# Activation transposes moved from TensorE to VectorE 32×32 blocks plus SBUF-to-SBUF block moves, with the sync queue put under manual order

A Trainium2 kernel in Tile, reviewed for correctness before it was run.

## The reference

~~~python
import numpy as np
import jax
import jax.numpy as jnp
def _softmax(x, axis=-1):
    return jax.nn.softmax(x, axis=axis)
def _gelu(x):
    return jax.nn.gelu(x, approximate=True)
def _silu(x):
    return jax.nn.silu(x)
def _sigmoid(x):
    return jax.nn.sigmoid(x)
def _layernorm(x, axis=-1, eps=1e-05):
    m = jnp.mean(x, axis=axis, keepdims=True)
    v = jnp.var(x, axis=axis, keepdims=True)
    return (x - m) / jnp.sqrt(v + eps)
def _scatter_add(tgt, idx, src, axis=0):
    return tgt.at[idx].add(src)
def _segment_sum(src, seg, n):
    return jax.ops.segment_sum(src, seg, n)
kernel_name = 'mk_seq_preln_d1_jaxref_r2_9c740d'
def setup_inputs(seed: int=0):
    np.random.seed(seed)
    _w = jnp.asarray
    def _L0_attn_setup():
        import jax, jax.numpy as jnp
        import numpy as np
        D_MODEL, N_HEADS = (512, 16)
        D_H = D_MODEL // N_HEADS
        D_HR = D_H // 2
        D_LATENT = 128
        THETA = 10000.0
        def rope(x, theta=THETA):
            S, d = (x.shape[-2], x.shape[-1])
            inv = theta ** (-jnp.arange(0, d, 2, dtype=jnp.float32) / d)
            ang = jnp.arange(S, dtype=jnp.float32)[:, None] * inv
            cos, sin = (jnp.cos(ang), jnp.sin(ang))
            x1, x2 = (x[..., 0::2], x[..., 1::2])
            r1 = x1 * cos - x2 * sin
            r2 = x1 * sin + x2 * cos
            return jnp.stack([r1, r2], axis=-1).reshape(x.shape)
        key = jax.random.key(seed)
        ks = jax.random.split(key, 9)
        s = lambda fan_in: 1.0 / np.sqrt(fan_in)
        return {'x': jax.random.normal(ks[0], (4, 1024, D_MODEL), jnp.float32), 'W_DQ': jax.random.normal(ks[1], (D_MODEL, D_LATENT), jnp.float32) * s(D_MODEL), 'W_UQ': jax.random.normal(ks[2], (D_LATENT, N_HEADS * D_H), jnp.float32) * s(D_LATENT), 'W_QR': jax.random.normal(ks[3], (D_LATENT, N_HEADS * D_HR), jnp.float32) * s(D_LATENT), 'W_DKV': jax.random.normal(ks[4], (D_MODEL, D_LATENT), jnp.float32) * s(D_MODEL), 'W_UK': jax.random.normal(ks[5], (D_LATENT, N_HEADS * D_H), jnp.float32) * s(D_LATENT), 'W_UV': jax.random.normal(ks[6], (D_LATENT, N_HEADS * D_H), jnp.float32) * s(D_LATENT), 'W_KR': jax.random.normal(ks[7], (D_MODEL, D_HR), jnp.float32) * s(D_MODEL), 'W_O': jax.random.normal(ks[8], (N_HEADS * D_H, D_MODEL), jnp.float32) * s(N_HEADS * D_H)}
    _L0_attn_in = _L0_attn_setup()
    def _L0_ffn_setup():
        import jax, jax.numpy as jnp
        import numpy as np
        BLOCK = 16
        _GRID = jnp.array([0.0, 0.5, 1.0, 1.5, 2.0, 3.0, 4.0, 6.0], dtype=jnp.float32)
        _MID = jnp.array([0.25, 0.75, 1.25, 1.75, 2.5, 3.5, 5.0], dtype=jnp.float32)
        def fp4_quant_dequant(x):
            shape = x.shape
            xb = x.reshape(shape[:-1] + (shape[-1] // BLOCK, BLOCK))
            scale = jnp.max(jnp.abs(xb), axis=-1, keepdims=True) / 6.0
            scale = jnp.maximum(scale, jnp.float32(1e-12))
            xn = xb / scale
            idx = jnp.searchsorted(_MID, jnp.abs(xn))
            q = _GRID[idx] * jnp.sign(xn) * scale
            return q.reshape(shape)
        def fp4_linear(x, w):
            xq = fp4_quant_dequant(x)
            wq = fp4_quant_dequant(w)
            return jnp.einsum('bsk,nk->bsn', xq, wq)
        key = jax.random.key(seed)
        k1, k2, k3, k4 = jax.random.split(key, 4)
        H, I = (512, 1408)
        x = jax.random.normal(k1, (4, 2048, H), dtype=jnp.float32)
        w_gate = jax.random.normal(k2, (I, H), dtype=jnp.float32) * 0.02
        w_up = jax.random.normal(k3, (I, H), dtype=jnp.float32) * 0.02
        w_down = jax.random.normal(k4, (H, I), dtype=jnp.float32) * 0.02
        return {'x': x, 'w_gate': w_gate, 'w_up': w_up, 'w_down': w_down}
    _L0_ffn_in = _L0_ffn_setup()
    _d = {'L0_attn_x': _L0_attn_in['x'], 'L0_attn_W_DQ': _L0_attn_in['W_DQ'], 'L0_attn_W_UQ': _L0_attn_in['W_UQ'], 'L0_attn_W_QR': _L0_attn_in['W_QR'], 'L0_attn_W_DKV': _L0_attn_in['W_DKV'], 'L0_attn_W_UK': _L0_attn_in['W_UK'], 'L0_attn_W_UV': _L0_attn_in['W_UV'], 'L0_attn_W_KR': _L0_attn_in['W_KR'], 'L0_attn_W_O': _L0_attn_in['W_O'], 'L0_ffn_w_gate': _L0_ffn_in['w_gate'], 'L0_ffn_w_up': _L0_ffn_in['w_up'], 'L0_ffn_w_down': _L0_ffn_in['w_down']}
    _x0 = _d['L0_attn_x']
    _d['L0_attn_x'] = jax.random.normal(jax.random.fold_in(jax.random.key(seed), 1), (8, 1024, 512), dtype=_x0.dtype)
    del _x0
    return _d
def reference(L0_attn_x, L0_attn_W_DQ, L0_attn_W_UQ, L0_attn_W_QR, L0_attn_W_DKV, L0_attn_W_UK, L0_attn_W_UV, L0_attn_W_KR, L0_attn_W_O, L0_ffn_w_gate, L0_ffn_w_up, L0_ffn_w_down):
    def _L0_attn_ref(x, W_DQ, W_UQ, W_QR, W_DKV, W_UK, W_UV, W_KR, W_O):
        import jax, jax.numpy as jnp
        import numpy as np
        D_MODEL, N_HEADS = (512, 16)
        D_H = D_MODEL // N_HEADS
        D_HR = D_H // 2
        D_LATENT = 128
        THETA = 10000.0
        def rope(x, theta=THETA):
            S, d = (x.shape[-2], x.shape[-1])
            inv = theta ** (-jnp.arange(0, d, 2, dtype=jnp.float32) / d)
            ang = jnp.arange(S, dtype=jnp.float32)[:, None] * inv
            cos, sin = (jnp.cos(ang), jnp.sin(ang))
            x1, x2 = (x[..., 0::2], x[..., 1::2])
            r1 = x1 * cos - x2 * sin
            r2 = x1 * sin + x2 * cos
            return jnp.stack([r1, r2], axis=-1).reshape(x.shape)
        B, S, _ = x.shape
        d_qk = D_H + D_HR
        c_q = x @ W_DQ
        Qc = (c_q @ W_UQ).reshape(B, S, N_HEADS, D_H).transpose(0, 2, 1, 3)
        Qr = (c_q @ W_QR).reshape(B, S, N_HEADS, D_HR).transpose(0, 2, 1, 3)
        Qr = rope(Qr)
        c_kv = x @ W_DKV
        Kc = (c_kv @ W_UK).reshape(B, S, N_HEADS, D_H).transpose(0, 2, 1, 3)
        Kr = rope((x @ W_KR)[:, None, :, :])
        Kr = jnp.broadcast_to(Kr, (B, N_HEADS, S, D_HR))
        V = (c_kv @ W_UV).reshape(B, S, N_HEADS, D_H).transpose(0, 2, 1, 3)
        Q = jnp.concatenate([Qc, Qr], axis=-1)
        K = jnp.concatenate([Kc, Kr], axis=-1)
        scores = jnp.einsum('bhqd,bhkd->bhqk', Q, K)
        scores = jnp.clip(scores, -80.0, 80.0)
        causal = jnp.tril(jnp.ones((S, S), dtype=bool))
        scores = jnp.where(causal, scores, -jnp.inf)
        weights = jax.nn.softmax(scores / jnp.sqrt(jnp.float32(d_qk)), axis=-1)
        attn = jnp.einsum('bhqk,bhkd->bhqd', weights, V)
        attn = attn.transpose(0, 2, 1, 3).reshape(B, S, N_HEADS * D_H)
        return attn @ W_O
    def _L0_ffn_ref(x, w_gate, w_up, w_down):
        import jax, jax.numpy as jnp
        import numpy as np
        BLOCK = 16
        _GRID = jnp.array([0.0, 0.5, 1.0, 1.5, 2.0, 3.0, 4.0, 6.0], dtype=jnp.float32)
        _MID = jnp.array([0.25, 0.75, 1.25, 1.75, 2.5, 3.5, 5.0], dtype=jnp.float32)
        def fp4_quant_dequant(x):
            shape = x.shape
            xb = x.reshape(shape[:-1] + (shape[-1] // BLOCK, BLOCK))
            scale = jnp.max(jnp.abs(xb), axis=-1, keepdims=True) / 6.0
            scale = jnp.maximum(scale, jnp.float32(1e-12))
            xn = xb / scale
            idx = jnp.searchsorted(_MID, jnp.abs(xn))
            q = _GRID[idx] * jnp.sign(xn) * scale
            return q.reshape(shape)
        def fp4_linear(x, w):
            xq = fp4_quant_dequant(x)
            wq = fp4_quant_dequant(w)
            return jnp.einsum('bsk,nk->bsn', xq, wq)
        gate = fp4_linear(x, w_gate)
        y = fp4_linear(x, w_up)
        h = jax.nn.silu(gate) * y
        return fp4_linear(h, w_down)
    x = L0_attn_x
    x = x + _L0_attn_ref(_layernorm(x, axis=-1), L0_attn_W_DQ, L0_attn_W_UQ, L0_attn_W_QR, L0_attn_W_DKV, L0_attn_W_UK, L0_attn_W_UV, L0_attn_W_KR, L0_attn_W_O)
    x = x + _L0_ffn_ref(_layernorm(x, axis=-1), L0_ffn_w_gate, L0_ffn_w_up, L0_ffn_w_down)
    return x
_drawn_inputs = setup_inputs
def setup_inputs(seed=0):
    import zlib
    import numpy as np
    out = dict(_drawn_inputs(seed))
    spreads = {}
    factors = {}
    for name, (base, spread) in spreads.items():
        noise = np.random.default_rng([zlib.crc32(name.encode()), seed]).standard_normal(out[name].shape)
        drawn = base * np.exp(spread * noise) if base else spread * noise
        out[name] = jnp.asarray(drawn.astype(out[name].dtype))
    for name, factor in factors.items():
        out[name] = (out[name] * factor).astype(out[name].dtype)
    return out
~~~

## The kernel before

This version passed the check below.

~~~python
from collections import deque
from contextlib import ExitStack
import numpy as np
import concourse.bass as bass
import concourse.tile as tile
from concourse import mybir
from concourse.masks import make_identity
from concourse._compat import with_exitstack
F32 = mybir.dt.float32
U32 = mybir.dt.uint32
AF = mybir.ActivationFunctionType
ALU = mybir.AluOpType
AX = mybir.AxisListType
PSUM = bass.MemoryType.PSUM
P = 128
B, S, D = 8, 1024, 512
NH, DH, DR = 16, 32, 16
LAT = 128
FF = 1408
EPS = 1e-5
NQ = NH // 4
U = 512
NT = U // P
NDC = D // P
NFC = FF // P
BLK = 16
FCH = [(0, 512), (512, 512), (1024, 384)]
SM_SCALE = 1.0 / float(np.sqrt(np.float32(DH + DR)))
E_HI = float(np.exp(80.0 * SM_SCALE))
E_LO = float(np.exp(-80.0 * SM_SCALE))
EXP_MASK = 0x7F800000
MAGIC = 1.5 * 2.0**22
BELOW_ONE = 1.0 - 2.0**-24
@with_exitstack
def tile_mla_then_fp4_ffn(
    ctx: ExitStack,
    tc: tile.TileContext,
    x: bass.AP,
    w_dq: bass.AP,
    w_q: bass.AP,
    w_dkv: bass.AP,
    w_uk: bass.AP,
    w_uv: bass.AP,
    w_kr: bass.AP,
    w_o: bass.AP,
    w_gate: bass.AP,
    w_up: bass.AP,
    w_down: bass.AP,
    rope: bass.AP,
    fold: bass.AP,
    out: bass.AP,
):
    nc = tc.nc
    const = ctx.enter_context(tc.tile_pool(name="const", bufs=1))
    p1 = ctx.enter_context(tc.tile_pool(name="p1", bufs=1))
    p2 = ctx.enter_context(tc.tile_pool(name="p2", bufs=2))
    p3 = ctx.enter_context(tc.tile_pool(name="p3", bufs=3))
    p4 = ctx.enter_context(tc.tile_pool(name="p4", bufs=4))
    small = ctx.enter_context(tc.tile_pool(name="small", bufs=2))
    ps_sc = ctx.enter_context(tc.tile_pool(name="ps_sc", bufs=1, space=PSUM))
    ps_av = ctx.enter_context(tc.tile_pool(name="ps_av", bufs=1, space=PSUM))
    ps_t = ctx.enter_context(tc.tile_pool(name="ps_t", bufs=3, space=PSUM))
    dram = ctx.enter_context(
        tc.tile_pool(name="dram", bufs=2 * B * NT, space=bass.MemoryType.DRAM)
    )
    ET = mybir.EngineType
    ctx.enter_context(tc.manual_schedule(engines={ET.PE, ET.DVE, ET.Activation}))
    class Clock:
        pe = dve = act = 0.0
        shape = None
        soon, later = deque(), deque()
        def lay(self, q):
            cost, run, _, ready = q.popleft()
            self.dve = max(self.dve, ready) + cost
            run()
        def fill(self, until):
            while True:
                for q in (self.soon, self.later):
                    if q and max(self.dve, q[0][3]) + q[0][0] <= until and q[0][3] <= self.dve:
                        break
                else:
                    return
                self.lay(q)
        def need(self, key):
            for q in (self.soon, self.later):
                n = max((i + 1 for i, x in enumerate(q) if x[2] == key), default=0)
                for _ in range(n):
                    self.lay(q)
    clk = Clock()
    def mm(dst, par=1, **kw):
        shape = kw.get("tile_position", ()) and "rows" or dst.shape[0]
        clk.pe += 0.00168 * dst.shape[-1] / par + (0.1 if shape != clk.shape else 0.0)
        clk.shape = shape
        nc.tensor.matmul(dst, **kw)
    def on_dve(cost, ready, run):
        clk.fill(ready)
        clk.dve = max(clk.dve, ready) + cost
        run()
    def on_act(cost, run):
        clk.act = max(clk.act, clk.pe + 0.3) + cost
        run()
    def copy_out(dst, src):
        on_act(0.1 + 0.0009 * src.free_size(), lambda: nc.scalar.copy(dst, src))
    def slack(cost, run, key, soon=False, ready=0.0):
        (clk.soon if soon else clk.later).append((cost, run, key, ready))
    ident = const.tile([P, P], F32, name="ident")
    make_identity(nc, ident)
    ones = const.tile([P, DH], F32, name="ones")
    nc.vector.memset(ones, 1.0)
    neg_half = const.tile([P, 1], F32, name="neg_half")
    nc.vector.memset(neg_half, -0.5)
    wdq = const.tile([P, NDC, LAT], F32, name="wdq")
    wdkv = const.tile([P, NDC, LAT], F32, name="wdkv")
    wkr = const.tile([P, NDC, 32], F32, name="wkr")
    wqc = const.tile([P, NH, DH], F32, name="wqc")
    wqr = const.tile([P, NH, DH], F32, name="wqr")
    wuk = const.tile([P, NH, DH], F32, name="wuk")
    wuv = const.tile([P, NH * DH], F32, name="wuv")
    rope_sb = const.tile([P, S], F32, name="rope_sb")
    fold_sb = const.tile([P, 32], F32, name="fold_sb")
    wg_T = const.tile([P, NDC, FF], F32, name="wg_T")
    wu_T = const.tile([P, NDC, FF], F32, name="wu_T")
    wd_T = const.tile([P, NFC, D], F32, name="wd_T")
    def rows_of(u, t):
        b, hf = divmod(u, 2)
        r0 = hf * U + t * P
        return b, slice(r0, r0 + P)
    def load_x(u, t, pool, tag):
        b, rows = rows_of(u, t)
        xt = pool.tile([P, D], F32, tag=tag, name=f"{tag}_{u}_{t}")
        nc.sync.dma_start(out=xt, in_=x[b, rows, :])
        return xt
    xls = {(0, t): load_x(0, t, p2, "xl") for t in range(2)}
    nc.scalar.dma_start(out=wdkv, in_=w_dkv.rearrange("(c p) n -> p c n", p=P))
    nc.scalar.dma_start(out=wdq, in_=w_dq.rearrange("(c p) n -> p c n", p=P))
    nc.scalar.dma_start(out=wkr, in_=w_kr.rearrange("(c p) n -> p c n", p=P)[:, :, 32:64])
    for g in range(4):
        nc.scalar.dma_start(out=rope_sb[32 * g : 32 * g + 32, :], in_=rope[32:64, :])
        nc.scalar.dma_start(out=fold_sb[32 * g : 32 * g + 32, :], in_=fold[32:64, 32:64])
    by_head = lambda w: w.rearrange("p (h n) -> p h n", n=64)
    nc.scalar.dma_start(out=wqc, in_=by_head(w_q)[:, :, 0:32])
    nc.scalar.dma_start(out=wqr, in_=by_head(w_q)[:, :, 32:64])
    nc.scalar.dma_start(out=wuk, in_=by_head(w_uk)[:, :, 0:32])
    nc.scalar.dma_start(out=wuv, in_=w_uv)
    def bank(name):
        return ps_t.tile([P, 512], F32, tag="t", name=name)
    def turn(src, dst, n):
        pt = bank("pt").rearrange("p (n k) -> p n k", k=P)
        for i in range(n):
            nc.tensor.transpose(pt[:, i, :], src[:, i * P : (i + 1) * P], ident)
            clk.pe += 0.11
        on_act(0.56, lambda: nc.scalar.copy(dst, pt[:, 0:n, :]))
    def quantize(q, width, key):
        nb = width // BLK
        q3 = q.rearrange("p (b k) -> p b k", k=BLK)
        got = {}
        def amax():
            got["sc"] = sc = p1.tile([P, 88], F32, tag="sc", name="sc")[:, :nb]
            got["rs"] = rs = p1.tile([P, 88], F32, tag="rs", name="rs")[:, :nb]
            nc.vector.tensor_reduce(rs, q3, AX.X, ALU.max, apply_absolute_value=True)
        def scales():
            sc, rs = got["sc"], got["rs"]
            nc.vector.tensor_scalar(sc, rs, 1.0 / 6.0, None, ALU.mult)
            nc.vector.scalar_tensor_tensor(rs, sc, -4.0, rs, ALU.mult, ALU.add)
            nc.vector.scalar_tensor_tensor(rs, sc, -2.0, rs, ALU.mult, ALU.add)
            nc.vector.scalar_tensor_tensor(sc, rs, 1.0 / 6.0, sc, ALU.mult, ALU.add)
            nc.vector.tensor_scalar(sc, sc, 1e-12, None, ALU.max)
            nc.vector.reciprocal(rs, sc)
        slack(0.06 + 0.0011 * width, amax, key)
        slack(1.1 + 0.008 * nb, scales, key)
        for o in range(0, width, 512):
            step = min(512, width - o)
            part, bl = q[:, o : o + step], slice(o // BLK, (o + step) // BLK)
            nbl = step // BLK
            part3 = part.rearrange("p (b k) -> p b k", k=BLK)
            def times(which, part3=part3, bl=bl, nbl=nbl):
                by = got[which][:, bl].unsqueeze(2).to_broadcast([P, nbl, BLK])
                if which == "sc":
                    nc.vector.tensor_tensor(part3, part3, by, ALU.mult)
                else:
                    nc.vector.scalar_tensor_tensor(
                        part3, part3, BELOW_ONE, by, ALU.mult, ALU.mult
                    )
            def steps(part=part, step=step):
                got["m"] = m = p1.tile([P, 512], F32, tag="m", name="m")[:, :step]
                nc.vector.tensor_scalar(
                    m.bitcast(U32), part.bitcast(U32), EXP_MASK, None, ALU.bitwise_and
                )
                nc.vector.tensor_scalar(m, m, 1.0, MAGIC, ALU.max, ALU.mult)
            def to_grid(op, part=part):
                nc.vector.tensor_tensor(part, part, got["m"], op)
            pass_cost = 0.06 + 0.00125 * step
            slack(pass_cost, lambda f=times: f("rs"), key)
            slack(1.2 * pass_cost, steps, key)
            slack(pass_cost, lambda f=to_grid: f(ALU.add), key)
            slack(pass_cost, lambda f=to_grid: f(ALU.subtract), key)
            slack(pass_cost, lambda f=times: f("sc"), key)
    def weight_pieces():
        chunks = []
        for c in range(NFC):
            rows = slice(c * P, (c + 1) * P)
            chunks.append((w_gate[rows, :], wg_T[:, :, rows], D))
            chunks.append((w_up[rows, :], wu_T[:, :, rows], D))
        for c in range(NDC):
            rows = slice(c * P, (c + 1) * P)
            for off, width in FCH:
                f0 = off // P
                chunks.append(
                    (w_down[rows, off : off + width], wd_T[:, f0 : f0 + width // P, rows], width)
                )
        raws = {}
        def load(i):
            src, _, width = chunks[i]
            raws[i] = p2.tile([P, FF], F32, tag="h", name="wraw")[:, :width]
            nc.sync.dma_start(out=raws[i], in_=src)
            quantize(raws[i], width, ("w", i))
        def piece(i):
            _, dst, width = chunks[i]
            if i == 0:
                load(0)
                load(1)
            clk.need(("w", i))
            turn(raws.pop(i), dst, width // P)
            if i + 2 < len(chunks):
                load(i + 2)
        return [(0.5, lambda i=i: piece(i)) for i in range(len(chunks))]
    def normed(xt, key):
        got = {}
        def stats():
            pool, tag = (small, "nx") if key[0] == "x" else (p1, "ny")
            own = pool.tile([P, 10], F32, tag=tag, name=tag)
            st, ve = own[:, 0:6], own[:, 8:9]
            got["mv"], got["rstd"] = mv, rstd = own[:, 6:8], own[:, 9:10]
            nc.vector.bn_stats(st, xt)
            nc.vector.bn_aggr(mv, st)
            nc.vector.tensor_scalar(ve, mv[:, 1:2], EPS, None, ALU.add)
            nc.gpsimd.tensor_tensor(rstd, ve, neg_half, ALU.pow)
        def scaled():
            nc.vector.tensor_scalar(
                xt, xt, got["mv"][:, 0:1], got["rstd"], ALU.subtract, ALU.mult
            )
        return [(0.9, stats, key), (0.5, scaled, key)]
    def begin_norms(jobs, soon=False):
        parts = [normed(*job) for job in jobs]
        for k in range(2):
            for part in parts:
                slack(*part[k], soon)
    proj = {}
    def project_pieces(u):
        hf = u % 2
        state = {}
        def fetch(*ts):
            for t in ts:
                if (u, t) not in xls:
                    xls[u, t] = load_x(u, t, p2, "xl")
        def norms(*ts):
            begin_norms([(xls[u, t], ("x", u, t)) for t in ts], True)
        def rows_turned(t):
            g, k = divmod(t, 2)
            if k == 0:
                state["xnT"] = p1.tile([P, NDC, 256], F32, tag="xnT", name=f"xnT_{u}_{g}")
            clk.need(("x", u, t))
            turn(xls.pop((u, t)), state["xnT"][:, :, k * P : (k + 1) * P], NDC)
        def latent(g, w, dst):
            cols = slice(g * 256, (g + 1) * 256)
            pp = bank("pp")
            for i in range(NDC):
                mm(
                    pp[:, :256],
                    lhsT=w[:, i, :],
                    rhs=state["xnT"][:, i, :],
                    start=(i == 0),
                    stop=(i == NDC - 1),
                )
            copy_out(dst[:, cols], pp[:, :256])
        def rotation(g):
            if g == 0:
                proj[u] = tuple(
                    pool.tile([P, U], F32, tag=tag, name=f"{tag}_{u}")
                    for pool, tag in ((p2, "cq"), (p2, "ckv"), (p3, "kr"))
                )
            pr = bank("pr")
            for i in range(NDC):
                mm(
                    pr[32 * i : 32 * i + 32, :256],
                    par=4,
                    lhsT=wkr[:, i, :],
                    rhs=state["xnT"][:, i, :],
                    start=True,
                    stop=True,
                )
            krp = p1.tile([P, 256], F32, tag="krp", name="krp")
            tab = rope_sb[:, hf * U + g * 256 : hf * U + (g + 1) * 256]
            on_dve(
                0.4, clk.pe + 0.3, lambda: nc.vector.tensor_tensor(krp, pr[:, :256], tab, ALU.mult)
            )
            state["krp"] = krp
            latent(g, wdkv, proj[u][1])
        def rotated(g):
            latent(g, wdq, proj[u][0])
            pf = bank("pf")
            for i in range(4):
                mm(
                    pf[32 * i : 32 * i + 32, :256],
                    par=4,
                    lhsT=fold_sb,
                    rhs=state["krp"],
                    start=True,
                    stop=True,
                )
            copy_out(proj[u][2][:, g * 256 : (g + 1) * 256], pf[:, :256])
        def both(*fs):
            for f in fs:
                f()
        return [
            (1.0, lambda: fetch(0, 1)),
            (1.5, lambda: norms(0, 1)),
            (0.5, lambda: rows_turned(0)),
            (0.5, lambda: both(lambda: rows_turned(1), lambda: fetch(2, 3))),
            (2.3, lambda: both(lambda: rotation(0), lambda: norms(2, 3))),
            (2.2, lambda: rotated(0)),
            (0.5, lambda: rows_turned(2)),
            (0.5, lambda: rows_turned(3)),
            (2.3, lambda: rotation(1)),
            (2.2, lambda: rotated(1)),
        ]
    values = {}
    def project_v(u):
        _, ckv, _ = proj[u]
        v = p2.tile([P, NT, NH * DH], F32, tag="v", name=f"v_{u}")
        for t in range(NT):
            pv = bank("pv")
            mm(pv, lhsT=ckv[:, t * P : (t + 1) * P], rhs=wuv, start=True, stop=True)
            copy_out(v[:, t, :], pv)
        values[u] = v
    keys, quads = {}, {}
    def quad_pieces(u, hq):
        b, hf = divmod(u, 2)
        heads = slice(4 * hq, 4 * hq + 4)
        quad = lambda w: w[:, heads, :].rearrange("p h n -> p (h n)")
        def content():
            cq, ckv, _ = proj[u]
            pk = bank("pk")
            mm(pk, lhsT=quad(wuk), rhs=ckv, start=True, stop=True)
            if hf == 0:
                kT = p4.tile([P, U], F32, tag="kT0", name=f"kT0_{u}_{hq}")
            else:
                kT = p2.tile([P, U], F32, tag="kT1", name=f"kT1_{u}_{hq}")
            copy_out(kT, pk)
            keys[u, hq] = kT
            pq = bank("pq")
            mm(pq, lhsT=quad(wqc), rhs=cq, start=True, stop=True)
            qc = p2.tile([P, U], F32, tag="qc", name=f"qc_{u}_{hq}")
            copy_out(qc, pq)
            quads[u, hq] = [qc]
        def rotary():
            cq, _, _ = proj[u]
            pr = bank("pqr")
            mm(pr, lhsT=quad(wqr), rhs=cq, start=True, stop=True)
            qr = p2.tile([P, U], F32, tag="qr", name=f"qr_{u}_{hq}")
            tab = rope_sb[:, hf * U : (hf + 1) * U]
            on_dve(0.7, clk.pe + 0.3, lambda: nc.vector.tensor_tensor(qr, pr, tab, ALU.mult))
            quads[u, hq].append(qr)
        return content, rotary
    pending, closing, silus = deque(), deque(), deque()
    def flush(n):
        while len(pending) > n:
            pending.popleft()()
    FIRST = 4
    live = {}
    def claim(name, key):
        if len(live) == 3:
            old = next(k for k, done in live.items() if done)
            clk.need(old)
            del live[old]
        live[key] = False
        return p3.tile([P, 4, 512], F32, tag="pT", name=name)
    def score_step(u, hq, j, qc, qr, acc, aT):
        b, hf = divmod(u, 2)
        first_q = max(0, j - 4 * hf)
        off = first_q * P
        wide = 2 * (U - off)
        uk = 2 * b + j // 4
        blk = slice((j % 4) * P, (j % 4 + 1) * P)
        sc = ps_sc.tile([P, 4, 512], F32, tag="sc", name="sc_ps")
        clk.pe = max(clk.pe, score_step.free)
        for keys_T, q_T, begin in ((keys[uk, hq], qc, True), (proj[uk][2], qr, False)):
            for i in range(4):
                rows = slice(32 * i, 32 * i + 32)
                mm(
                    sc[:, i, off:],
                    par=4,
                    lhsT=keys_T[rows, blk],
                    rhs=q_T[rows, off:],
                    start=begin,
                    stop=not begin,
                    tile_position=(32 * i, 0),
                )
        key = ("sum", u, hq, j)
        pT = claim("pT", key)
        halves = [slice(0, 2), slice(2, 4)]
        done = []
        for k, half in enumerate(halves):
            part = pT[:, half, off:]
            on_act(
                0.18 + 0.00083 * wide,
                lambda: nc.scalar.activation(
                    part, sc[:, 2 * k : 2 * k + 2, off:], AF.Exp, scale=SM_SCALE
                ),
            )
            done.append(clk.act)
        score_step.free = clk.act + 0.1
        while silus:
            silus.popleft()()
        for half, ready in zip(halves, done):
            part = pT[:, half, off:]
            on_dve(
                0.1 + 0.00062 * wide,
                ready,
                lambda: nc.vector.tensor_scalar(part, part, E_HI, E_LO, ALU.min, ALU.max),
            )
            if j >= 4 * hf:
                diag = pT[:, half, off : off + P]
                nc.gpsimd.affine_select(
                    out=diag,
                    in_=diag,
                    pattern=[[0, 2], [1, P]],
                    compare_op=ALU.is_ge,
                    fill=0.0,
                    base=0,
                    channel_multiplier=-1,
                )
        ready = clk.dve + (0.7 if j >= 4 * hf else 0.1)
        last = j == 4 * hf + 3
        summed = u >= FIRST
        if j == 0:
            acc.append(pT)
        elif summed:
            for half in halves:
                whole, part = acc[0][:, half, off:], pT[:, half, off:]
                slack(
                    0.08 + 0.00125 * wide,
                    lambda a=whole, b=part: nc.vector.tensor_tensor(a, a, b, ALU.add),
                    key,
                    True,
                    ready,
                )
        def weigh():
            v = values[uk]
            if j == 0:
                acc.append(ps_av.tile([P, U], F32, tag="num", name="num"))
                if not summed:
                    acc.append(bank("den"))
            clk.pe = max(clk.pe, ready)
            for dst in acc[1:]:
                for i in range(4):
                    h = 4 * hq + i
                    mm(
                        dst[32 * i : 32 * i + 32, off:],
                        par=4,
                        lhsT=v[:, j % 4, h * DH : (h + 1) * DH] if dst is acc[1] else ones,
                        rhs=pT[:, i, off:],
                        start=(j == 0),
                        stop=last,
                        skip_group_check=True,
                    )
            live[key] = j > 0 or not summed
            if last:
                copy_out(aT, acc[1])
                if summed:
                    closing.append(divide)
                else:
                    normalise(acc[2])
        def divide():
            clk.need(key)
            clk.pe = max(clk.pe, clk.dve)
            den = bank("den")
            for i in range(4):
                mm(
                    den[32 * i : 32 * i + 32, :],
                    par=4,
                    lhsT=ones,
                    rhs=acc[0][:, i, :],
                    start=True,
                    stop=True,
                )
            del live["sum", u, hq, 0]
            normalise(den)
        def normalise(den):
            clk.need("normal")
            rc = p1.tile([P, U], F32, tag="rc", name="rc")
            one = p1.tile([P, U // 32], F32, tag="one", name="one")
            blocks = lambda x: x.rearrange("p (b k) -> p b k", k=32)
            wide_one = one.unsqueeze(2).to_broadcast([P, U // 32, 32])
            on_dve(0.65, clk.pe + 0.3, lambda: nc.vector.transpose(rc, den))
            slack(0.2, lambda: nc.vector.reciprocal(one, blocks(rc)[:, :, 0]), "normal", True)
            slack(0.65, lambda: nc.vector.transpose(blocks(rc), wide_one), "normal", True)
            slack(0.7, lambda: nc.vector.tensor_tensor(aT, aT, rc, ALU.mult), "normal", True)
        pending.append(weigh)
    score_step.free = 0.0
    fillers, urgent = deque(), deque()
    def attention(u):
        hf = u % 2
        nj = 4 * hf + 4
        widths = [U - max(0, j - 4 * hf) * P for j in range(nj)]
        widths = [w + 192 for w in widths]
        whole, spent = NQ * sum(widths), 0
        total, gone = sum(c for c, _ in fillers), 0.0
        aTs = []
        for hq in range(NQ):
            qc, qr = quads.pop((u, hq))
            acc = []
            aT = p4.tile([P, U], F32, tag="aT", name=f"aT_{u}_{hq}")
            aTs.append(aT)
            ahead = deque(quad_pieces(u, hq + 1) if hq + 1 < NQ else ())
            for j in range(nj):
                score_step(u, hq, j, qc, qr, acc, aT)
                flush(1)
                if urgent and j == 2:
                    fetch_wo()
                if ahead and j >= nj - 3:
                    ahead.popleft()()
                spent += widths[j]
                while fillers and (gone + fillers[0][0] / 2) * whole < total * spent:
                    c, run = fillers.popleft()
                    run()
                    gone += c
                if hq == 0 and j == 0:
                    project_v(u)
                if closing and j == 1:
                    closing.popleft()()
                while urgent and j == 2:
                    urgent.popleft()()
        return aTs
    mids, outs = {}, {}
    def fetch_wo():
        outs["wo"] = claim("wo", "wo")
        nc.sync.dma_start(out=outs["wo"], in_=w_o.rearrange("(c p) n -> p c n", p=P))
    def out_proj(u, t, aTs):
        wo = outs["wo"]
        if t == 0:
            outs[u, 0] = load_x(u, 0, p3, "xo")
            clk.need("normal")
        if t + 1 < NT:
            outs[u, t + 1] = load_x(u, t + 1, p3, "xo")
        xt = outs.pop((u, t))
        po = bank("po")
        for i in range(NQ):
            mm(
                po,
                lhsT=aTs[i][:, t * P : (t + 1) * P],
                rhs=wo[:, i, :],
                start=(i == 0),
                stop=(i == NQ - 1),
            )
        on_dve(0.7, clk.pe + 0.3, lambda: nc.vector.tensor_tensor(xt, po, xt, ALU.add))
        mid = dram.tile([P, D], F32, tag="mid", name=f"mid_{u}_{t}")
        nc.sync.dma_start(out=mid, in_=xt)
        mids[u, t] = mid
        if t == NT - 1:
            del live["wo"]
    tiles = [(u, t) for u in range(2 * B) for t in range(NT)]
    ys, hs, ends = {}, {}, {}
    def fetch(n):
        ys[n] = p2.tile([P, D], F32, tag="y", name=f"y_{n}")
        nc.sync.dma_start(out=ys[n], in_=mids[tiles[n]])
    def begin(n):
        begin_norms([(ys[n], ("y", n))])
        quantize(ys[n], D, ("y", n))
    def hidden(n, w, off, width):
        pg = bank("pg")[:, :width]
        for i in range(NDC):
            mm(
                pg,
                lhsT=ys[n][:, i, :],
                rhs=w[:, i, off : off + width],
                start=(i == 0),
                stop=(i == NDC - 1),
            )
        return pg
    def turned(n):
        clk.need(("y", n))
        yT = p1.tile([P, NDC, P], F32, tag="yT", name="yT")
        turn(ys[n], yT, NDC)
        ys[n] = yT
        hs[n] = p2.tile([P, FF], F32, tag="h", name="h")
    def gate(n, k):
        off, width = FCH[k]
        copy_out(hs[n][:, off : off + width], hidden(n, wg_T, off, width))
        if k == 2:
            silus.append(
                lambda: on_act(4.0, lambda: nc.scalar.activation(hs[n], hs[n], AF.Silu))
            )
    def up(n, k):
        while silus:
            silus.popleft()()
        off, width = FCH[k]
        h = hs[n][:, off : off + width]
        pg = hidden(n, wu_T, off, width)
        on_dve(
            0.1 + 0.00115 * width,
            max(clk.pe + 0.3, clk.act),
            lambda: nc.vector.tensor_tensor(h, pg, h, ALU.mult),
        )
        if k == 2:
            ys.pop(n)
            quantize(hs[n], FF, ("h", n))
    hTs = {}
    def hidden_turned(n, k):
        if k == 0:
            clk.need(("h", n))
            hTs[n] = p1.tile([P, NFC, P], F32, tag="hT", name="hT")
            ends[n] = p3.tile([P, D], F32, tag="xo", name=f"xr_{n}")
            nc.sync.dma_start(out=ends[n], in_=mids.pop(tiles[n]))
        off, width = FCH[k]
        f0, c = off // P, width // P
        turn(hs[n][:, off : off + width], hTs[n][:, f0 : f0 + c, :], c)
    def down(n):
        hT = hTs[n]
        pd = bank("pd")
        for i in range(NFC):
            mm(pd, lhsT=hT[:, i, :], rhs=wd_T[:, i, :], start=(i == 0), stop=(i == NFC - 1))
            if i == 3:
                hidden_turned(n, 2)
                hs.pop(n)
            if i == 7 and n + 2 < len(tiles):
                turned(n + 2)
        hTs.pop(n)
        xt = ends.pop(n)
        on_dve(0.7, clk.pe + 0.3, lambda: nc.vector.tensor_tensor(xt, pd, xt, ALU.add))
        u, t = tiles[n]
        b, rows = rows_of(u, t)
        nc.sync.dma_start(out=out[b, rows, :], in_=xt)
    def ffn_pieces():
        last = len(tiles) - 1
        yield 0.0, 0, lambda: fetch(0)
        yield 0.0, 0, lambda: begin(0)
        yield 0.5, 0, lambda: turned(0)
        for n in range(last + 1):
            for k in range(3):
                yield (3.4, 3.4, 2.6)[k], n, lambda n=n, k=k: gate(n, k)
                if k < 2 and n < last:
                    yield 0.0, n + 1, lambda n=n, f=(fetch, begin)[k]: f(n + 1)
            if n > 0:
                yield 0.5, n, lambda n=n: hidden_turned(n - 1, 0)
            yield 3.4, n, lambda n=n: up(n, 0)
            if n > 0:
                yield 0.5, n, lambda n=n: hidden_turned(n - 1, 1)
            yield 3.4, n, lambda n=n: up(n, 1)
            yield 2.6, n, lambda n=n: up(n, 2)
            if n > 0:
                yield 10.3, min(n + 1, last), lambda n=n: down(n - 1)
            else:
                yield 0.5, 1, lambda: turned(1)
        for k in range(2):
            yield 0.5, last, lambda k=k: hidden_turned(last, k)
        yield 9.8, last, lambda: down(last)
    ffn = deque(ffn_pieces())
    n_units = 2 * B
    def merged(own, other):
        own, other = deque(own), deque(other)
        whole = [max(1e-9, sum(c for c, _ in x)) for x in (own, other)]
        gone = [0.0, 0.0]
        while own or other:
            k = 0 if own and (not other or gone[0] * whole[1] <= gone[1] * whole[0]) else 1
            c, run = (own, other)[k].popleft()
            gone[k] += c
            yield c, run
    weight_work = deque(weight_pieces())
    n_weights = len(weight_work)
    for _, run in project_pieces(0):
        run()
    for run in quad_pieces(0, 0):
        run()
    for u in range(n_units):
        if u > 0:
            urgent.extend(lambda t=t, aTs=aTs: out_proj(u - 1, t, aTs) for t in range(NT))
        own = []
        if u + 1 < n_units:
            own.extend(project_pieces(u + 1))
            content, rotary = quad_pieces(u + 1, 0)
            own.extend([(1.7, content), (0.9, rotary)])
        take = []
        if u < FIRST:
            upto = n_weights * (5, 18, 23, 36)[u] // 36
            while weight_work and n_weights - len(weight_work) < upto:
                take.append(weight_work.popleft())
        else:
            left = sum((13, 5)[v % 2 == 0] for v in range(u, n_units))
            within = sum(c for c, n, _ in ffn if n < len(tiles) - NT)
            budget = within * (13, 5)[u % 2 == 0] / left
            while ffn and budget > 0 and ffn[0][1] < NT * u:
                c, _, run = ffn.popleft()
                budget -= c
                take.append((c, run))
        fillers.extend(merged(own, take))
        aTs = attention(u)
        while fillers:
            fillers.popleft()[1]()
    flush(0)
    while closing:
        closing.popleft()()
    fetch_wo()
    for t in range(NT):
        out_proj(n_units - 1, t, aTs)
        for _ in range(4):
            if ffn and ffn[0][1] < len(tiles) - NT:
                ffn.popleft()[2]()
    while ffn:
        ffn.popleft()[2]()
def _rope_table():
    f = np.float32
    inv = f(10000.0) ** (-np.arange(0, DR, 2, dtype=f) / f(DR))
    ang = np.arange(S, dtype=f)[:, None] * inv.astype(f)
    cos, sin = np.cos(ang).T, np.sin(ang).T
    table = np.ones((2, 64, S), f)
    table[:, 32:48] = np.repeat(cos, 2, axis=0)
    table[:, 48:64:2] = -sin
    table[:, 49:64:2] = sin
    return np.ascontiguousarray(table.reshape(P, S))
def _fold():
    m = np.zeros((P, P), np.float32)
    for h in (32, 96):
        for i in range(DR):
            for r in (0, DR):
                for c in (0, DR):
                    m[h + r + i, h + c + i] = 1.0
    return m
def _swapped(w):
    r, n = w.shape
    return w.reshape(r, n // 2, 2)[:, :, ::-1].reshape(r, n)
def kernel(**inputs):
    import concourse.bacc as _bacc
    from concourse.bass_utils import run_bass_kernel_spmd as _run
    a = {k: np.asarray(v) for k, v in inputs.items()}
    w_qr, w_kr = a["L0_attn_W_QR"], a["L0_attn_W_KR"]
    heads = lambda w, d: w.reshape(LAT, NH, d)
    w_q = np.concatenate(
        [heads(a["L0_attn_W_UQ"], DH), heads(w_qr, DR), heads(_swapped(w_qr), DR)], axis=2
    ).reshape(LAT, NH * 64)
    uk = heads(a["L0_attn_W_UK"], DH)
    w_uk = np.concatenate([uk, np.zeros_like(uk)], axis=2).reshape(LAT, NH * 64)
    one = np.concatenate([np.zeros((D, 32), w_kr.dtype), w_kr, _swapped(w_kr)], axis=1)
    w_kr2 = np.concatenate([one, one], axis=1)
    given = [
        ("x", a["L0_attn_x"]),
        ("w_dq", a["L0_attn_W_DQ"]),
        ("w_q", w_q),
        ("w_dkv", a["L0_attn_W_DKV"]),
        ("w_uk", w_uk),
        ("w_uv", a["L0_attn_W_UV"]),
        ("w_kr", w_kr2),
        ("w_o", a["L0_attn_W_O"]),
        ("w_gate", a["L0_ffn_w_gate"]),
        ("w_up", a["L0_ffn_w_up"]),
        ("w_down", a["L0_ffn_w_down"]),
        ("rope", _rope_table()),
        ("fold", _fold()),
    ]
    nc = _bacc.Bacc("TRN2", target_bir_lowering=False, num_devices=1)
    arrays, args = {}, []
    for name, v in given:
        v = np.ascontiguousarray(v)
        arrays[f"in_{name}_dram"] = v
        args.append(
            nc.dram_tensor(
                f"in_{name}_dram", v.shape, mybir.dt.from_np(v.dtype), kind="ExternalInput"
            ).ap()
        )
    args.append(nc.dram_tensor("out_0_dram", (B, S, D), F32, kind="ExternalOutput").ap())
    with tile.TileContext(nc) as tc:
        tile_mla_then_fp4_ffn(tc, *args)
    r = _run(nc, [arrays], core_ids=[0])
    return r.results[0]["out_0_dram"]
~~~

## The change

The change takes activation transposes off TensorE and ScalarE. VectorE transposes 32×32 blocks in place, and sixteen DMAs per tile on the sync queue carry the blocks to their transposed positions in `xnT`, `yT` and `hT`. Input rows now arrive as pairs in one `xp` tile. The first unit keeps the TensorE path, with all four of its row tiles loaded early, so that start-up does not wait for the moves. The sync queue joins the manually ordered engines so that loads and moves issue in the order written.

~~~diff
--- before.py
+++ after.py
@@ -63,9 +63,9 @@
     dram = ctx.enter_context(
         tc.tile_pool(name="dram", bufs=2 * B * NT, space=bass.MemoryType.DRAM)
     )
     ET = mybir.EngineType
-    ctx.enter_context(tc.manual_schedule(engines={ET.PE, ET.DVE, ET.Activation}))
+    ctx.enter_context(tc.manual_schedule(engines={ET.PE, ET.DVE, ET.Activation, ET.SP}))
     class Clock:
         pe = dve = act = 0.0
         shape = None
         soon, later = deque(), deque()
@@ -88,9 +88,9 @@
                     self.lay(q)
     clk = Clock()
     def mm(dst, par=1, **kw):
         shape = kw.get("tile_position", ()) and "rows" or dst.shape[0]
-        clk.pe += 0.00168 * dst.shape[-1] / par + (0.1 if shape != clk.shape else 0.0)
+        clk.pe += 0.00168 * dst.free_size() / par + (0.1 if shape != clk.shape else 0.0)
         clk.shape = shape
         nc.tensor.matmul(dst, **kw)
     def on_dve(cost, ready, run):
         clk.fill(ready)
@@ -124,14 +124,23 @@
     def rows_of(u, t):
         b, hf = divmod(u, 2)
         r0 = hf * U + t * P
         return b, slice(r0, r0 + P)
+    def load_pair(u, g):
+        b, hf = divmod(u, 2)
+        r0 = hf * U + g * 2 * P
+        xp = p1.tile([P, 2, D], F32, tag="xp", name=f"xp_{u}_{g}")
+        nc.sync.dma_start(out=xp, in_=x[b, r0 : r0 + 2 * P, :].rearrange("(t p) d -> p t d", p=P))
+        return xp
     def load_x(u, t, pool, tag):
         b, rows = rows_of(u, t)
         xt = pool.tile([P, D], F32, tag=tag, name=f"{tag}_{u}_{t}")
         nc.sync.dma_start(out=xt, in_=x[b, rows, :])
         return xt
-    xls = {(0, t): load_x(0, t, p2, "xl") for t in range(2)}
+    pair = p1.tile([P, 2, D], F32, tag="xp", name="xp_0_0")
+    for t in range(2):
+        nc.sync.dma_start(out=pair[:, t, :], in_=x[0, t * P : (t + 1) * P, :])
+    first_x = [pair[:, t, :] for t in range(2)] + [load_x(0, t, p2, "y") for t in range(2, NT)]
     nc.scalar.dma_start(out=wdkv, in_=w_dkv.rearrange("(c p) n -> p c n", p=P))
     nc.scalar.dma_start(out=wdq, in_=w_dq.rearrange("(c p) n -> p c n", p=P))
     nc.scalar.dma_start(out=wkr, in_=w_kr.rearrange("(c p) n -> p c n", p=P)[:, :, 32:64])
     for g in range(4):
@@ -149,8 +158,20 @@
         for i in range(n):
             nc.tensor.transpose(pt[:, i, :], src[:, i * P : (i + 1) * P], ident)
             clk.pe += 0.11
         on_act(0.56, lambda: nc.scalar.copy(dst, pt[:, 0:n, :]))
+    def turn_blocks(part, key, soon=False):
+        slack(0.72, lambda: nc.vector.transpose(part, part), key, soon)
+    def move_blocks(src, dst):
+        src4 = src.rearrange("p (n q k) -> p q n k", q=4, k=32)
+        for g in range(4):
+            for q in range(4):
+                nc.sync.dma_start(
+                    out=dst[32 * q : 32 * q + 32, :, 32 * g : 32 * g + 32],
+                    in_=src4[32 * g : 32 * g + 32, q],
+                )
+        return max(clk.dve, clk.pe) + MOVE
+    MOVE = 9.0
     def quantize(q, width, key):
         nb = width // BLK
         q3 = q.rearrange("p (b k) -> p b k", k=BLK)
         got = {}
@@ -194,8 +215,10 @@
             slack(1.2 * pass_cost, steps, key)
             slack(pass_cost, lambda f=to_grid: f(ALU.add), key)
             slack(pass_cost, lambda f=to_grid: f(ALU.subtract), key)
             slack(pass_cost, lambda f=times: f("sc"), key)
+            if key[0] != "w":
+                turn_blocks(part, key)
     def weight_pieces():
         chunks = []
         for c in range(NFC):
             rows = slice(c * P, (c + 1) * P)
@@ -248,28 +271,35 @@
     proj = {}
     def project_pieces(u):
         hf = u % 2
         state = {}
-        def fetch(*ts):
-            for t in ts:
-                if (u, t) not in xls:
-                    xls[u, t] = load_x(u, t, p2, "xl")
-        def norms(*ts):
-            begin_norms([(xls[u, t], ("x", u, t)) for t in ts], True)
-        def rows_turned(t):
-            g, k = divmod(t, 2)
-            if k == 0:
-                state["xnT"] = p1.tile([P, NDC, 256], F32, tag="xnT", name=f"xnT_{u}_{g}")
-            clk.need(("x", u, t))
-            turn(xls.pop((u, t)), state["xnT"][:, :, k * P : (k + 1) * P], NDC)
+        def fetch(g):
+            state["xp"] = load_pair(u, g)
+        def norms(g):
+            pair = state["xp"]
+            begin_norms([(pair[:, t, :], ("x", u, g)) for t in range(2)], True)
+            for t in range(2):
+                turn_blocks(pair[:, t, :], ("x", u, g), True)
+        def settle(g):
+            clk.need(("x", u, g))
+            state["xnT"] = xnT = p1.tile([P, 2 * NDC, P], F32, tag="xnT", name=f"xnT_{u}_{g}")
+            state["ready"] = move_blocks(state["xp"].rearrange("p t d -> p (t d)"), xnT)
+        def settle_first(g):
+            tiles_in = first_x[2 * g : 2 * g + 2]
+            state["xnT"] = xnT = p1.tile([P, 2 * NDC, P], F32, tag="xnT", name=f"xnT_{u}_{g}")
+            for t in range(2):
+                clk.need(("x", 0, 2 * g + t))
+                turn(tiles_in[t], xnT[:, t * NDC : (t + 1) * NDC, :], NDC)
+        def chunk(i):
+            return state["xnT"].rearrange("p (t c) k -> p c t k", t=2)[:, i]
         def latent(g, w, dst):
             cols = slice(g * 256, (g + 1) * 256)
             pp = bank("pp")
             for i in range(NDC):
                 mm(
-                    pp[:, :256],
+                    pp[:, :256].rearrange("p (t k) -> p t k", t=2),
                     lhsT=w[:, i, :],
-                    rhs=state["xnT"][:, i, :],
+                    rhs=chunk(i),
                     start=(i == 0),
                     stop=(i == NDC - 1),
                 )
             copy_out(dst[:, cols], pp[:, :256])
@@ -278,15 +308,16 @@
                 proj[u] = tuple(
                     pool.tile([P, U], F32, tag=tag, name=f"{tag}_{u}")
                     for pool, tag in ((p2, "cq"), (p2, "ckv"), (p3, "kr"))
                 )
+            clk.pe = max(clk.pe, state.get("ready", 0.0))
             pr = bank("pr")
             for i in range(NDC):
                 mm(
-                    pr[32 * i : 32 * i + 32, :256],
+                    pr[32 * i : 32 * i + 32, :256].rearrange("p (t k) -> p t k", t=2),
                     par=4,
                     lhsT=wkr[:, i, :],
-                    rhs=state["xnT"][:, i, :],
+                    rhs=chunk(i),
                     start=True,
                     stop=True,
                 )
             krp = p1.tile([P, 256], F32, tag="krp", name="krp")
@@ -311,17 +342,20 @@
             copy_out(proj[u][2][:, g * 256 : (g + 1) * 256], pf[:, :256])
         def both(*fs):
             for f in fs:
                 f()
+        if u == 0:
+            begin_norms([(first_x[t], ("x", 0, t)) for t in range(NT)], True)
+            runs = [(settle_first, rotation, rotated), (settle_first, rotation, rotated)]
+            return [(1.0, lambda f=f, g=g: f(g)) for g in range(2) for f in runs[g]]
         return [
-            (1.0, lambda: fetch(0, 1)),
-            (1.5, lambda: norms(0, 1)),
-            (0.5, lambda: rows_turned(0)),
-            (0.5, lambda: both(lambda: rows_turned(1), lambda: fetch(2, 3))),
-            (2.3, lambda: both(lambda: rotation(0), lambda: norms(2, 3))),
+            (1.0, lambda: fetch(0)),
+            (1.5, lambda: norms(0)),
+            (2.5, lambda: settle(0)),
+            (1.0, lambda: fetch(1)),
+            (2.3, lambda: both(lambda: rotation(0), lambda: norms(1))),
             (2.2, lambda: rotated(0)),
-            (0.5, lambda: rows_turned(2)),
-            (0.5, lambda: rows_turned(3)),
+            (2.5, lambda: settle(1)),
             (2.3, lambda: rotation(1)),
             (2.2, lambda: rotated(1)),
         ]
     values = {}
@@ -577,15 +611,18 @@
                 start=(i == 0),
                 stop=(i == NDC - 1),
             )
         return pg
+    arrive = {}
     def turned(n):
         clk.need(("y", n))
         yT = p1.tile([P, NDC, P], F32, tag="yT", name="yT")
-        turn(ys[n], yT, NDC)
+        arrive["y", n] = move_blocks(ys[n], yT)
         ys[n] = yT
-        hs[n] = p2.tile([P, FF], F32, tag="h", name="h")
     def gate(n, k):
+        if k == 0:
+            clk.pe = max(clk.pe, arrive.pop(("y", n)))
+            hs[n] = p2.tile([P, FF], F32, tag="h", name="h")
         off, width = FCH[k]
         copy_out(hs[n][:, off : off + width], hidden(n, wg_T, off, width))
         if k == 2:
             silus.append(
@@ -605,27 +642,20 @@
         if k == 2:
             ys.pop(n)
             quantize(hs[n], FF, ("h", n))
     hTs = {}
-    def hidden_turned(n, k):
-        if k == 0:
-            clk.need(("h", n))
-            hTs[n] = p1.tile([P, NFC, P], F32, tag="hT", name="hT")
-            ends[n] = p3.tile([P, D], F32, tag="xo", name=f"xr_{n}")
-            nc.sync.dma_start(out=ends[n], in_=mids.pop(tiles[n]))
-        off, width = FCH[k]
-        f0, c = off // P, width // P
-        turn(hs[n][:, off : off + width], hTs[n][:, f0 : f0 + c, :], c)
+    def hidden_turned(n):
+        clk.need(("h", n))
+        hTs[n] = p1.tile([P, NFC, P], F32, tag="hT", name="hT")
+        arrive["h", n] = move_blocks(hs.pop(n), hTs[n])
+        ends[n] = p3.tile([P, D], F32, tag="xo", name=f"xr_{n}")
+        nc.sync.dma_start(out=ends[n], in_=mids.pop(tiles[n]))
     def down(n):
+        clk.pe = max(clk.pe, arrive.pop(("h", n)))
         hT = hTs[n]
         pd = bank("pd")
         for i in range(NFC):
             mm(pd, lhsT=hT[:, i, :], rhs=wd_T[:, i, :], start=(i == 0), stop=(i == NFC - 1))
-            if i == 3:
-                hidden_turned(n, 2)
-                hs.pop(n)
-            if i == 7 and n + 2 < len(tiles):
-                turned(n + 2)
         hTs.pop(n)
         xt = ends.pop(n)
         on_dve(0.7, clk.pe + 0.3, lambda: nc.vector.tensor_tensor(xt, pd, xt, ALU.add))
         u, t = tiles[n]
@@ -641,21 +671,17 @@
                 yield (3.4, 3.4, 2.6)[k], n, lambda n=n, k=k: gate(n, k)
                 if k < 2 and n < last:
                     yield 0.0, n + 1, lambda n=n, f=(fetch, begin)[k]: f(n + 1)
             if n > 0:
-                yield 0.5, n, lambda n=n: hidden_turned(n - 1, 0)
-            yield 3.4, n, lambda n=n: up(n, 0)
+                yield 0.0, n, lambda n=n: hidden_turned(n - 1)
+            for k in range(3):
+                yield (3.4, 3.4, 2.6)[k], n, lambda n=n, k=k: up(n, k)
+            if n < last:
+                yield 0.0, n + 1, lambda n=n: turned(n + 1)
             if n > 0:
-                yield 0.5, n, lambda n=n: hidden_turned(n - 1, 1)
-            yield 3.4, n, lambda n=n: up(n, 1)
-            yield 2.6, n, lambda n=n: up(n, 2)
-            if n > 0:
-                yield 10.3, min(n + 1, last), lambda n=n: down(n - 1)
-            else:
-                yield 0.5, 1, lambda: turned(1)
-        for k in range(2):
-            yield 0.5, last, lambda k=k: hidden_turned(last, k)
-        yield 9.8, last, lambda: down(last)
+                yield 9.5, n, lambda n=n: down(n - 1)
+        yield 0.0, last, lambda: hidden_turned(last)
+        yield 9.5, last, lambda: down(last)
     ffn = deque(ffn_pieces())
     n_units = 2 * B
     def merged(own, other):
         own, other = deque(own), deque(other)
~~~

## The check

The check is the build for the chip, then a run in the instruction-level simulator with its race detector on. The run must end, and the outputs must be finite and agree with the reference within bounds. The ways it can end:

A. it passes
B. a data race: two accesses to the same memory (SBUF, PSUM or DRAM) that nothing orders, a PSUM bank conflict among them
C. a semaphore race: a wait that different increments can meet, or an increment or clear that is not ordered with a wait and can change what the wait sees
D. deadlock or hang: instructions wait on each other for ever, whether the build finds the cycle, the simulator stops, or the run times out
E. NaN or inf turns up in an output or on the way
F. wrong values: finite, but they differ from the reference by more than the check allows
G. a read of memory that was never written or still holds another tile's data, or an access out of bounds
H. the build refuses the kernel: no space, an operand or instruction that the hardware rules do not allow, or a check of the builder such as low-precision accumulation
I. the chip stops the program with an error

## The review, before the run

**Slots under manual order, start-up (least trust).** VectorE runs strictly in traced order, because `manual_schedule` lists `ET.DVE`. A VectorE write to a new tile of a full tag can therefore run only if every VectorE access to the evicted tile was traced earlier.

The new first-unit branch calls `begin_norms([(first_x[t], ("x", 0, t)) for t in range(NT)], True)`, which is four jobs. `begin_norms` loops `for k in range(2): for part in parts`, so the `soon` queue holds stats0, stats1, stats2, stats3, scaled0, scaled1, scaled2, scaled3.

Each `stats` takes `own = pool.tile([P, 10], F32, tag=tag, ...)`. For an "x" key the pool is `small` and the tag is "nx". `small` has `bufs=2`.

- stats0 writes nx slot 0 and stats1 writes nx slot 1.
- stats2 runs `nc.vector.bn_stats(st, xt)` into a third nx tile and needs the slot of stats0 or stats1.
- The stats0 tile is still needed: scaled0 reads `got["mv"][:, 0:1]` and `got["rstd"]`. Its release waits for that read.
- scaled0 is a VectorE instruction placed after stats2 and stats3.

`settle_first(0)` calls `clk.need(("x", 0, 0))`. The last item with that key is scaled0 at index 4, so five items are laid: stats0 to stats3, then scaled0. `fill` also pops from the front, so it cannot change this order. The third `bn_stats` waits for scaled0, and scaled0 sits behind it on the same in-order engine. That is a cycle. The old code normed two tiles at a time, exactly the two slots. GpSimd's `pow` is free to move but cannot break a VectorE-to-VectorE cycle.

**Other slots, traced in program order.**
- `xp` (1 slot): `fetch(1)` follows `settle(0)`, and the next unit's `fetch(0)` follows `settle(1)`. Safe.
- `xnT` (1 slot): each settle follows the previous `rotated`, which holds the last matmul reading it. Safe.
- `yT` (1 slot): `turned(n + 1)` follows `up(n, 2)`. Safe.
- `hT` (1 slot): `hidden_turned(n - 1)` follows `down(n - 2)`. Safe.
- `h` (2 slots): `hs[n]` is first taken in `gate(n, 0)`, after `hs[n-2]` was moved. Safe.
- `y` (2 slots): the start-up tiles for t=2,3 are finished before `fetch(0)`. Safe.
- `ny` (1 slot) gets one job per `begin_norms`. Safe.
- `xo` (3 slots): at most two from `out_proj` plus one in `ends`. Safe.
- The later `norms(g)` queues two jobs for two nx slots. Safe.

**Layout of the moves.** After the block transpose, src[32g+a, 128n+32q+b] holds X[32g+b, 128n+32q+a]. The DMA puts it at dst[32q+a, n, 32g+b], so dst[d, n, token] = X[token, 128n+d]. This is correct. For `xp`, n = 4t+c, which matches `chunk(i)` with "(t c)". Widths 512 and 384 are multiples of 32.

**Ordering.** The block transposes carry the quantize or norm key, so `need` lays them before `move_blocks`. Tile then orders DMA reads after the VectorE writes, and matmuls after the DMA writes. No manual semaphores appear, so B and C have little room.

**Shapes and space.** `xp` takes 4 KiB per partition and replaces two 2 KiB `xl` slots. `xnT` keeps its size. The rearranged matmul outputs stay within one bank at 256 fp32 columns. `dst.free_size()` is needed now that some outputs are 3-D; it only feeds the clock model.

**Numerics.** The transposes and moves keep fp32 unchanged. All 16 moves cover every block of the destination, so no unwritten bytes are read.

Chances: A 6%, B 2%, C 1%, D 85%, E 0.5%, F 1.5%, G 1%, H 2.5%, I 0.5%.

Forecast: D.

## The result

The version deadlocked.

~~~text
DeadlockException: Deadlock detected!
Tile xp_1_0_261 (needed by I-262, InstDMACopy from kernel.py::132) is waiting for a slot of tag 'xp' of pool 'p1' (bufs=1); all of that tag's slots are held by xp_0_0_107.
Tile nx_140 (needed by I-141, InstBNStats from kernel.py::257) is waiting for a slot of tag 'nx' (without tag= or offset=, a tile's tag is its name) of pool 'small' (bufs=2); all of that tag's slots are held by nx_130, nx_135.
If the tiles on a line above must be live at the same time, raise bufs= for their tag or give some of them another tag.
  line 797, in kernel: with tile.TileContext(nc) as tc:
~~~

## Why

**The fault.** The first unit now queues all four row tiles in one call: `begin_norms([(first_x[t], ("x", 0, t)) for t in range(NT)], True)`. Inside `begin_norms`, `for k in range(2): for part in parts` puts every `stats` ahead of every `scaled`. The `soon` queue is then stats0, stats1, stats2, stats3, scaled0, scaled1, scaled2, scaled3.

Each `stats` for an "x" key takes a tile with tag "nx" from `small`, which was made with `bufs=2`. Each `scaled` reads `got["mv"][:, 0:1]` and `got["rstd"]` from that tile. An nx slot is therefore free only after the matching `scaled` has run.

**Code order on VectorE.** `settle_first(0)` calls `clk.need(("x", 0, 0))`. The last item with that key is scaled0, the fifth in the queue, so five items are emitted: stats0 to stats3, then scaled0.

- The holders come first: stats0 and stats1 take the two slots.
- The waiter comes next: the `bn_stats` of stats2 needs a third nx tile.
- The instructions that would free the holders, scaled0 and scaled1, come after the waiter.

`ET.DVE` is in `manual_schedule`, so VectorE keeps this order. The `bn_stats` waits for a slot that only a later instruction of its own engine can free.

**The message.** The numbers agree with this count. nx_130, nx_135 and nx_140 step by five, which fits one tile plus the four instructions of `stats`. I-141, `InstBNStats`, directly follows nx_140. So nx_140 is the tile of stats2, held up by those of stats0 and stats1.

**The xp line is a consequence.** In code order xp_0_0 is the holder. It is loaded at start-up, normalised in place by scaled0 and scaled1, and last read by the turns in `settle_first(0)`. The waiter xp_1_0 comes later, from `load_pair` in the next unit's `fetch(0)`. All uses of xp_0_0 precede it, so the single slot makes no cycle alone. It stays held because scaled0 and scaled1 are stuck behind the third `bn_stats`. Raising `bufs` for "xp" would leave the nx cycle in place.

**What has nothing to do with it.** VectorE was already under manual order before, so adding `ET.SP` does not create the nx cycle. The block transposes, `move_blocks` and the new FFN order play no part in it. The old code was safe because `norms(0, 1)` queued two jobs, and both `rows_turned` calls had emitted scaled0 and scaled1 before `norms(2, 3)` was queued. The new `norms(g)` for later units also queues two.

**Smallest repair (not run).** Queue the first unit in pairs: `for g in range(2): begin_norms([(first_x[t], ("x", 0, t)) for t in (2 * g, 2 * g + 1)], True)`. The order becomes stats0, stats1, scaled0, scaled1, stats2, stats3, scaled2, scaled3. Each nx tile is then released before its slot is wanted again, which removes the cycle itself. Giving "nx" four slots would also satisfy the count, also not run.

**Not settled.** No repaired run is shown. Whether the rest of the change builds and gives right values, including the block moves and the sync queue's manual order, is open.

## On a chip

The exception arises while the tile context is closed, so no program reaches the chip. By the code, the same VectorE order with the slot waits in place would hang there too: the Trainium skill, on the page "TensorE: Matmul & The Clock Gate", calls VectorE's queue strict FIFO, so a later instruction could not run first to free the slot.

## The review in hindsight

The review was right, and by the right cause. The deciding step was to write out the queue from `for k in range(2): for part in parts` with four jobs and set it against `bufs=2` of `small`. It then placed the third `bn_stats` before scaled0 on an in-order engine. It also checked that `fill` pops from the front and so cannot change that order.

There is one small gap in its slot lines. Its `xp` line says "the next unit's `fetch(0)` follows `settle(1)`", but the first unit has no `settle`. It has `settle_first`, and only group 0 sits in an xp tile. The handover from xp_0_0 to xp_1_0, which the tool listed, was thus not worked out. The verdict that `xp` has no cycle of its own still follows from the code.

## What to carry to other kernels

When a change enlarges a batch that runs all first stages before any second stage, compare the batch size with the slots of every tile that lives from one stage to the next. On an engine under manual order, the instruction that frees a slot must be emitted before the instruction that needs it. When a deadlock message lists several tiles, place each waiter and holder in code order: a line whose holder is finished earlier in the code may only be stuck behind the real cycle.
